# A change to a kernel

A Trainium2 kernel in raw Bass. Each change is traced through the code before it is run; then its result is given, and at the end why.

## The inputs

The reference program's inputs, by name, type and shape:

~~~text
L0_attn_x: float32 [16, 512, 128]
L0_attn_Wq: float32 [128, 128]
L0_attn_Wk: float32 [32, 128]
L0_attn_Wv: float32 [32, 128]
L0_attn_Wo: float32 [128, 128]
L0_attn_q_gain: float32 [16]
L0_attn_pair_mix: float32 [8, 2, 2]
L0_ffn_router_w: float32 [8, 128]
L0_ffn_w_gate: float32 [8, 256, 128]
L0_ffn_w_up: float32 [8, 256, 128]
L0_ffn_w_down: float32 [8, 128, 256]
~~~

## The kernel

This version passes the check below. Parts that the changes do not touch are left out, as marked.

~~~python
from contextlib import ExitStack
import concourse.bass as bass
import numpy as np
from concourse import mybir
F32 = mybir.dt.float32
F32R = mybir.dt.float32r
BF16 = mybir.dt.bfloat16
I32 = mybir.dt.int32
U32 = mybir.dt.uint32
ALU = mybir.AluOpType
ACT = mybir.ActivationFunctionType
AX = mybir.AxisListType
P = 128
SEQS, SEQ = 16, 512
DIM, HEADS, KV, HD = 128, 16, 4, 8
J = HEADS // KV
WIN = 32
CH = P // WIN
TPS = SEQ // P
NT = SEQS * TPS
TOK = SEQS * SEQ
QF, KF = HEADS * HD, KV * HD
RF = QF + KF
PF = 2 * RF + KF
EXP, FF = 8, 256
CAP = TOK + P
SLACK = EXP * (P - 1) // P
NB = 2 * NT + SLACK + 1
JITTER = 2.0 * 0.01
RT_OPS = 17
SPARE = 8
ROWS = EXP * CAP + SPARE * P
CELLS = SEQS * EXP
U = 8
RMS_EPS, LN_EPS = 1e-6, 1e-5
NEG = -1.7e38
assert NB % U == 0 and KF == WIN and QF == P
(L_XHAT, L_PROJ, L_RMS, L_TR, L_KBD, L_SMAX, L_ST, L_PV, L_OUT) = (2, 3, 4, 5, 6, 7, 8, 9, 10)
(L_WO, L_NB2, L_XN2, L_TX2, L_RT, L_RANK, L_SCAT) = (11, 12, 13, 14, 15, 17, 21)
PRO = 24
(B_LOAD, B_BT, B_GU, B_HT, B_DN, B_STORE) = (0, 2, 3, 4, 5, 6)
C_FIRST = 4
class At:
    def __init__(self, i, c):
        self.i, self.c = i, c
    def live(self, n):
        return not isinstance(self.i, int) or 0 <= U * self.i + self.c < n
    @property
    def n(self):
        return self.i * U + self.c
    def mod(self, m):
        return self.c % m
    def per(self, m):
        return self.i * (U // m) + self.c // m
def wait(eng, sem, value):
    if not isinstance(value, int) or value > 0:
        eng.wait_ge(sem, value)
def apart(eng, passed):
    eng.sem_inc(passed, 1)
def run(eng, chain, per, q, at=0):
    count = [at]
    def link(ins):
        count[0] += 1
        ins.then_inc(chain, 1)
        eng.wait_ge(chain, q * per + count[0])
    return link
def steps(eng, total, pro, end, body):
    for s in range(pro):
        body(lambda lag, s=s: At(s // U, s % U - lag))
    with eng.Fori(pro // U, end // U) as i:
        for u in range(U):
            body(lambda lag, u=u: At(i, u - lag))
    for s in range(end, total):
        body(lambda lag, s=s: At(s // U, s % U - lag))
def kernel_body(nc, x, w_proj, rope, gain, wo_self, wo_pair, mix_self, mix_pair, w_router,
                w_gu, w_dn, ident_in, ident16_in, kvmask_in, oneblk_in, smq_in, smk_in, stsel_in,
                stmask_in, tri_in, region_in, cells_in, out):
    xs_dram = nc.dram_tensor("expert_in", (ROWS, DIM), F32, kind="Internal").ap()
    ys_dram = nc.dram_tensor("expert_out", (NB * P, DIM), F32, kind="Internal").ap()
    v_dram = nc.dram_tensor("v_rows", (TOK, KF), F32, kind="Internal").ap()
    x_v = x.rearrange("(t p) d -> p t d", p=P)
    out_v = out.rearrange("(t p) d -> p t d", p=P)
    with ExitStack() as ctx:
        def sb(name, shape, dt=F32):
            return ctx.enter_context(nc.sbuf_tensor(name, shape, dt))
        def sem(name):
            return ctx.enter_context(nc.semaphore(name))
# ... lines 88 to 95 left out
        wdn = sb("wdn", [P, EXP, 2, DIM])
        ident, ident16 = sb("ident", [P, P]), sb("ident16", [P, P], BF16)
        kvmask = sb("kvmask", [P, 2, KV, WIN])
        oneblk = sb("oneblk", [P, KF])
# ... lines 100 to 103 left out
        region = sb("region", [P, EXP])
        cells = sb("cells", [P, 2 * CELLS + 2 + EXP + NB])
        zero = sb("zero", [P, DIM])
        xa = sb("xa", [P, NT, DIM])
        st1, mv1 = sb("st1", [P, TPS, 6]), sb("mv1", [P, 2, TPS, 2])
        ln1, rs1, nb1 = sb("ln1", [P, 2, TPS]), sb("rs1", [P, 2, TPS]), sb("nb1", [P, 2, TPS])
        st2, mv2 = sb("st2", [P, TPS, 6]), sb("mv2", [P, 2, TPS, 2])
        ln2, rs2, nb2 = sb("ln2", [P, 2, TPS]), sb("rs2", [P, 2, TPS]), sb("nb2", [P, 2, TPS])
        xh, xhT = sb("xh", [P, 4, DIM]), sb("xhT", [P, 4, P])
        sq, ss = sb("sq", [P, 4, RF]), sb("ss", [P, 4, RF // HD])
# ... lines 114 to 145 left out
        tabs, tail = sb("tabs", [1, 2 * P], I32), sb("tail", [1, EXP], I32)
        digits, packed = sb("digits", [1, NB // U, U]), sb("packed", [1, NB // U], I32)
        summed = sb("summed", [1, NB // U])
        xb, xbT = sb("xb", [P, 4, DIM]), sb("xbT", [P, 4, P])
        sil, h, hT = sb("sil", [P, 2, FF]), sb("h", [P, 4, FF]), sb("hT", [P, 4, FF])
        yb = sb("yb", [P, 4, DIM])
        ga = sb("ga", [P, 8, 2, DIM])
        acc, oo = sb("acc", [P, 2, DIM]), sb("oo", [P, 4, DIM])
        chb = ctx.enter_context(nc.psum_tensor("chb", [P, CH, 512], F32))
        pp, pv, tp, pm = (ctx.enter_context(nc.psum_tensor(n, [P, 512], F32))
                          for n in ("pp", "pv", "tp", "pm"))
        tp16 = tp[0:2 * CH * KV, P:P + P // 2].bitcast(BF16)
        LG, PREF, TOT = P, P + TPS * EXP, P + 2 * TPS * EXP
        c_attn, c_moe, c_mem, c_tab, c_zero = (sem(n) for n in (
            "const_attn", "const_moe", "const_mem", "const_tab", "const_zero"))
        passed = sem("passed")
        x_in, v_saved, v_in = sem("x_in"), sem("v_saved"), sem("v_in")
        chain, rt_chain, rk_chain, tb_chain = (sem(n) for n in ("dve_chain", "rt_chain", "rk_chain", "tb_chain"))
        rec_ok, mh_ok, acc_ok = sem("rec_ok"), sem("mh_ok"), sem("acc_ok")
        ln1_stats, act_ln, rstd1, nb1_ok = sem("ln1_stats"), sem("act_ln"), sem("rstd1"), sem("nb1_ok")
        ln2_stats, rstd2, nb2_ok = sem("ln2_stats"), sem("rstd2"), sem("nb2_ok")
        xh_ok, tx_done, xhT_ok, proj_done = sem("xh_ok"), sem("tx_done"), sem("xhT_ok"), sem("proj_done")
# ... lines 168 to 172 left out
        ty_done, yT_ok, wo_done, x2_ok = sem("ty_done"), sem("yT_ok"), sem("wo_done"), sem("x2_ok")
# ... lines 174 to 179 left out
        xb_in = [sem(f"xb_in{n}") for n in range(4)]
        yb_out = [sem(f"yb_out{n}") for n in range(4)]
        bt_done, xbT_ok, gu_done, sil_ok, h_ok = (sem(n) for n in ("bt_done", "xbT_ok", "gu_done", "sil_ok", "h_ok"))
# ... lines 183 to 186 left out
        bt_ps, dn_ps = (tp, pm), (pp, pv)
        block = ctx.enter_context(nc.Block())
        @block.sync
        def _(sp):
            def load_x(q):
                sp.dma_start(xa[:, bass.ds(q * TPS, TPS), :],
                             x_v[:, bass.ds(q * TPS, TPS), :]).then_inc(x_in, 16)
# ... lines 194 to 232 left out
            def addr(b):
                return sp.value_load(tabs[0:1, bass.ds(b, 1)], min_val=0, max_val=ROWS - P)
            def load(b):
                at = addr(b.n)
                wait(sp, bt_done, b.n - 3)
                sp.dma_start(xb[:, b.mod(4), :], xs_dram[bass.ds(at, P), :])\
                  .then_inc(xb_in[b.mod(4)], 16)
            def store(b):
                sp.wait_ge(yb_ok, b.n + 1)
                sp.dma_start(ys_dram[bass.ds(b.n * P, P), :], yb[:, b.mod(4), :])\
                  .then_inc(yb_out[b.mod(4)], 16)
            def slot(at, only=None):
                b = at(B_LOAD)
                if b.live(NB):
                    load(b)
                b = at(B_STORE)
                if b.live(NB):
                    store(b)
            def store_out(k, par):
                sp.wait_ge(comb_ok, k + 2)
                apart(sp, passed)
                sp.dma_start(out_v[:, bass.ds(k, 2), :], oo[:, 2 * par:2 * par + 2, :])\
                  .then_inc(stored[par], 16)
            def turn(i, first=None, second=None):
                for u in range(U):
                    slot(lambda lag, u=u: At(i, u - lag))
                    if u == 2 and second is not None:
                        store_out(second * TPS + 2, 1)
                    if u == 6 and first is not None:
                        store_out(first * TPS, 0)
            turn(0)
            with sp.Fori(1, C_FIRST) as i:
                turn(i)
            turn(C_FIRST, 0)
            with sp.Fori(C_FIRST + 1, NB // U) as i:
                turn(i, i - C_FIRST, i - C_FIRST - 1)
            for s in range(NB, NB + B_STORE):
                slot(lambda lag, s=s: At(s // U, s % U - lag))
            in_b = NB // U - C_FIRST
            store_out((in_b - 1) * TPS + 2, 1)
            with sp.Fori(in_b, SEQS) as m:
# ... lines 274 to 278 left out
        def _(act):
            for dst, src in ((ident, ident_in), (wp, w_proj), (tab, rope), (gn, gain), (wos, wo_self),
                             (wop, wo_pair), (mixs, mix_self), (mixp, mix_pair), (wr, w_router),
                             (ident16, ident16_in), (kvmask, kvmask_in), (oneblk, oneblk_in),
# ... lines 283 to 290 left out
            def step(at):
# ... lines 292 to 323 left out
                    if t.mod(4) == 0:
                        wait(act, v_saved, (t.per(4) - 1) * 16)
                    nc.scalar.copy(vtok[:, t.mod(8), :], pp[:, 2 * RF:PF]).then_inc(v_ok, 1)
                t = at(L_XHAT)
                if t.live(NT):
                    v, par = t.mod(4), t.mod(8) // 4
                    act.wait_ge(nb1_ok, t.per(4) + 1)
                    wait(act, tx_done, t.n - 3)
                    nc.scalar.activation(xh[:, v, :], xa[:, t.n, :], ACT.Identity, scale=rs1[:, par, v:v + 1],
                                         bias=nb1[:, par, v:v + 1]).then_inc(xh_ok, 1)
                t = at(L_KBD)
                if t.live(NT):
                    act.wait_ge(kbd_ok, t.n + 1)
                    nc.scalar.copy(kbdr[:, t.mod(4), :, :, :, :], kbd[:, t.mod(4), :, :, :, :]).then_inc(kbdr_ok, 1)
                for half in range(2):
                    t = at(L_XN2 + half)
                    if t.live(NT) and t.mod(4) == 3:
                        par = t.mod(8) // 4
                        act.wait_ge(nb2_ok, t.per(4) + 1)
                        wait(act, scat[par], t.per(8) * 2 * TPS * 16)
                        for v in (2 * half, 2 * half + 1):
                            last = nc.scalar.activation(xn2[:, TPS * par + v, :], xa[:, t.n - 3 + v, :], ACT.Identity,
                                                        scale=rs2[:, par, v:v + 1], bias=nb2[:, par, v:v + 1])
                        last.then_inc(xn2_ok, 1)
                for lag, u, stats, mv, ln, rs, done in ((1, 0, ln1_stats, mv1, ln1, rs1, rstd1),
                                                        (L_NB2, 3, ln2_stats, mv2, ln2, rs2, rstd2)):
                    t = at(lag)
                    if t.live(NT) and t.mod(4) == u:
                        par, q = t.mod(8) // 4, t.per(4)
                        act.wait_ge(stats, 2 * (q + 1))
                        nc.scalar.activation(ln[:, par, :], mv[:, par, :, 1], ACT.Ln, bias=LN_EPS).then_inc(done, 1)
                        act.wait_ge(done, 2 * q + 1)
                        nc.scalar.activation(rs[:, par, :], ln[:, par, :], ACT.Exp, scale=-0.5).then_inc(done, 1)
                t = at(L_ST)
                if t.live(NT):
                    r = t.mod(2)
                    wait(act, pv_done, t.n - 1)
                    for half in range(2):
                        act.wait_ge(st_done, 2 * t.n + half + 1)
                        if t.mod(4) == 0 and half == 0:
                            nc.scalar.activation(pT[:, r, 0, 0:P], chb[:, 0, 0:P], ACT.Exp)
                            last = nc.scalar.activation(pT[:, r, 1, :], chb[:, 1, 0:2 * P], ACT.Exp)
                        else:
                            two = slice(2 * half, 2 * half + 2)
                            last = nc.scalar.activation(pT[:, r, two, :], chb[:, two, 0:2 * P], ACT.Exp)
                        last.then_inc(exp_ok, 1)
                t = at(L_SMAX)
                if t.live(NT):
                    act.wait_ge(tm_done, t.n + 1)
                    wait(act, st_done, 2 * t.n - 2)
                    nc.scalar.copy(stmov[0:2 * CH * KV, t.mod(2), :, :],
                                   tp16.unsqueeze(1).to_broadcast([2 * CH * KV, 2, P])).then_inc(stm_ok, 1)
                t = at(L_OUT)
                if t.live(NT):
                    act.wait_ge(ty_done, t.n + 1)
                    wait(act, wo_done, t.n - 1)
                    nc.scalar.copy(yT[:, t.mod(2), :], tp[:, 2 * P:3 * P]).then_inc(yT_ok, 1)
                t = at(L_RT + 1)
                if t.live(NT) and t.mod(4) == 3:
                    act.wait_ge(dd_ok, t.per(4) + 1)
                    nc.scalar.activation(ee[:, :, :, :], dd[:, :, :, :], ACT.Exp).then_inc(ee_ok, 1)
                t = at(L_TX2)
                if t.live(NT) and t.mod(4) == 3:
                    act.wait_ge(tx2_done, t.per(4) + 1)
                    wait(act, lg_done, t.per(4))
                    nc.scalar.copy(xn2T[:, :, :], tp[:, :].rearrange("p (v n) -> p v n", v=TPS)).then_inc(xn2T_ok, 1)
            act.wait_ge(c_mem, 1)
            steps(act, NT + L_SCAT + 1, PRO, NT, step)
            def slot(at):
                b = at(B_BT)
                if b.live(NB):
                    act.wait_ge(bt_done, b.n + 1)
                    wait(act, gu_done, b.n - 3)
                    nc.scalar.copy(xbT[:, b.mod(4), :], bt_ps[b.mod(2)][:, 0:P]).then_inc(xbT_ok, 1)
                b = at(B_HT)
                if b.live(NB):
                    act.wait_ge(ht_done, b.n + 1)
                    wait(act, dn_done, b.n - 3)
                    nc.scalar.copy(hT[:, b.mod(4), :], chb[:, 2 + b.mod(2), 0:FF]).then_inc(hT_ok, 1)
                b = at(B_GU)
                if b.live(NB):
                    act.wait_ge(gu_done, b.n + 1)
                    wait(act, h_ok, b.n - 1)
                    nc.scalar.activation(sil[:, b.mod(2), :], chb[:, b.mod(2), 0:FF], ACT.Silu).then_inc(sil_ok, 1)
            act.preload_act_table_set("silu_and_others")
            steps(act, NB + B_STORE, U, NB, slot)
        @block.tensor
        def _(pe):
            pe.wait_ge(c_attn, 20 * 16)
            pe.wait_ge(c_mem, 3)
            def step(at):
                t = at(L_SMAX)
                if t.live(NT):
# ... lines 417 to 419 left out
                    for pair in range(2):
                        wait(pe, exp_ok, 2 * t.n - 3 + pair)
                        rows = slice(pair * 2 * WIN, (pair + 1) * 2 * WIN)
                        both_chunks = [(c, P if r == 0 and c == 0 else 2 * P) for c in (2 * pair, 2 * pair + 1)]
                        for c, w in both_chunks:
                            nc.tensor.matmul(chb[:, c, 0:w], smq[:, :], smk[:, 0:w], start=True, stop=False)
                        for c, w in both_chunks:
                            k = kbdr[rows, r, c % 2, :, :, :].rearrange("p a b c -> p (a b c)")
                            last = nc.tensor.matmul(chb[:, c, 0:w], qr[rows, r, :], k[:, 0:w],
                                                    start=False, stop=True)
                        last.then_inc(smax_done, 1)
                t = at(L_PROJ)
                if t.live(NT):
                    pe.wait_ge(xh_ok, t.n + 1)
                    b = at(L_TX2 + 1)
                    if b.live(NT) and b.mod(4) == 3:
                        pe.wait_ge(xn2T_ok, b.per(4) + 1)
                    b = at(L_OUT + 1)
                    if b.live(NT):
                        pe.wait_ge(yT_ok, b.n + 1)
                    b = at(L_SMAX + 1)
                    if b.live(NT):
                        pe.wait_ge(stm_ok, b.n + 1)
                    nc.tensor.transpose(tp[:, 0:P], xh[:, t.mod(4), :], ident[:, :]).then_inc(tx_done, 1)
                t = at(L_RT)
                if t.live(NT) and t.mod(4) == 3:
                    pe.wait_ge(xn2T_ok, t.per(4) + 1)
                    b = at(L_WO + 1)
                    if b.live(NT):
                        pe.wait_ge(x2_ok, b.n + 1)
                    b = at(L_RANK + 2)
                    if b.live(NT):
                        pe.wait_ge(rank_read, b.per(4) + 1)
                    for v in range(TPS):
                        last = nc.tensor.matmul(pm[:, LG + v * EXP:LG + (v + 1) * EXP], xn2T[:, v, :], wr[:, :],
                                                start=True, stop=True)
                    last.then_inc(lg_done, 1)
                t = at(L_WO)
                if t.live(NT):
                    pe.wait_ge(yT_ok, t.n + 1)
                    b = at(L_RANK + 1)
                    if b.live(NT) and b.mod(4) == 3:
                        pe.wait_ge(rank_read, b.per(4) + 1)
                    b = at(L_RT)
                    if b.live(NT) and b.mod(4) == 3:
                        pe.wait_ge(lg_read, b.per(4) + 1)
                    nc.tensor.matmul(pm[:, 0:DIM], yT[:, t.mod(2), :], wo[:, :], start=True, stop=True)\
                      .then_inc(wo_done, 1)
                t = at(L_PROJ)
                if t.live(NT):
                    pe.wait_ge(xhT_ok, t.n + 1)
                    wait(pe, t12_ok, t.n)
                    nc.tensor.matmul(pp[:, 0:PF], xhT[:, t.mod(4), :], wp[:, :], start=True, stop=True)\
                      .then_inc(proj_done, 1)
                t = at(L_ST)
                if t.live(NT):
# ... lines 476 to 479 left out
                    for pair in range(2):
# ... lines 481 to 485 left out
                        rows = slice(pair * 2 * WIN, (pair + 1) * 2 * WIN)
                        both_chunks = [(c, 1 if r == 0 and c == 0 else 2) for c in (2 * pair, 2 * pair + 1)]
                        for c, halves in both_chunks:
                            nc.tensor.matmul(chb[:, c, 0:halves * P], stsel[:, c, :], mov[:, 0:halves * P],
                                             start=True, stop=False)
                        for c, halves in both_chunks:
                            for half in range(halves):
                                last = nc.tensor.matmul(chb[:, c, half * P:(half + 1) * P], k[rows, c % 2, half, :],
                                                        qk[rows, r, 0:QF], start=False, stop=(half == halves - 1))
                        last.then_inc(st_done, 1)
                t = at(L_RANK)
                if t.live(NT) and t.mod(4) == 3:
                    pe.wait_ge(both_ok, t.per(4) + 1)
                    b = at(L_WO)
                    pe.wait_ge(x2_ok, b.n + 1 if b.live(NT) else NT)
                    pref = pm[:, PREF:PREF + TPS * EXP].rearrange("p (v e) -> p v e", v=TPS)
                    m = both[:, t.mod(8) // 4, :, :]
                    nc.tensor.matmul(pm[:, PREF:PREF + TPS * EXP], tri[:, 0, :], m.rearrange("p v e -> p (v e)"),
                                     start=True, stop=False, skip_group_check=True)
                    for v in range(TPS - 1):
                        n = TPS - 1 - v
                        nc.tensor.matmul(pref[:, v + 1:TPS, :], tri[:, 1, :],
                                         m[:, v, :].unsqueeze(1).to_broadcast([P, n, EXP]),
                                         start=False, stop=(v == TPS - 2), skip_group_check=True)
                    for v in range(TPS):
                        last = nc.tensor.matmul(pm[:, TOT:TOT + EXP], tri[:, 1, :], m[:, v, :], start=False,
                                                stop=(v == TPS - 1), skip_group_check=True)
                    last.then_inc(rank_done, 1)
                t = at(L_SMAX)
                if t.live(NT):
# ... lines 516 to 519 left out
                    else:
                        b = at(L_OUT + 1)
                        if b.live(NT):
                            pe.wait_ge(yT_ok, b.n + 1)
                    nc.tensor.transpose(tp16, mm[:, t.mod(2), :, :].rearrange("p a b -> p (a b)"), ident16[:, :])\
                      .then_inc(tm_done, 1)
                t = at(L_PV)
                if t.live(NT):
# ... lines 528 to 531 left out
                    for what in range(2):
                        for half in range(2):
                            for c in range(CH):
                                first = t.mod(4) == 0 and c == 0
                                if half == 1 and first:
                                    continue
                                if what == 1:
# ... lines 539 to 541 left out
                                else:
                                    lhs = vext[:, r, c - 1, :] if c else vext[:, r - 1, CH - 1, :]
                                last = nc.tensor.matmul(pv[c * WIN:(c + 1) * WIN, what * P:(what + 1) * P], lhs,
                                                        pT[:, t.mod(2), c, half * P:(half + 1) * P],
                                                        start=(half == 0), stop=(half == 1 or first),
# ... lines 547 to 549 left out
                if t.live(NT):
# ... lines 551 to 555 left out
                    if b.live(NT):
                        pe.wait_ge(yT_ok, b.n + 1)
                    nc.tensor.transpose(tp[:, 2 * P:3 * P], y[:, t.mod(2), :], ident[:, :]).then_inc(ty_done, 1)
                t = at(L_TX2)
                if t.live(NT) and t.mod(4) == 3:
                    par = t.mod(8) // 4
                    pe.wait_ge(xn2_ok, 2 * (t.per(4) + 1))
# ... lines 563 to 568 left out
                    for v in range(TPS):
                        last = nc.tensor.transpose(tp[:, v * P:(v + 1) * P], xn2[:, TPS * par + v, :], ident[:, :])
                    last.then_inc(tx2_done, 1)
            steps(pe, NT + L_SCAT + 1, PRO, NT, step)
            pe.wait_ge(cols_ok, 1)
            for n in range(4):
                last = nc.tensor.transpose(pm[0:1, n * P:(n + 1) * P], cols[:, n:n + 1], ident[:, :])
            last.then_inc(colsT_done, 1)
            pe.wait_ge(tabs_ok, 1)
            pe.wait_ge(c_moe, 32)
            def experts(i):
                return pe.value_load(packed[0:1, bass.ds(i, 1)], min_val=0, max_val=EXP ** U - 1)
            def slot(at, expert, load=None):
                b = at(B_GU)
                if b.live(NB):
                    e = expert(b)
                    pe.wait_ge(xbT_ok, b.n + 1)
                    wait(pe, h_ok, b.n - 1)
                    nc.tensor.matmul(chb[:, b.mod(2), :], xbT[:, b.mod(4), :], wgu[:, e, :],
                                     start=True, stop=True).then_inc(gu_done, 1)
                if load:
                    load()
                b = at(B_HT)
                if b.live(NB):
                    pe.wait_ge(h_ok, b.n + 1)
                    wait(pe, hT_ok, b.n - 1)
                    for k in range(2):
                        last = nc.tensor.transpose(chb[:, 2 + b.mod(2), k * P:(k + 1) * P],
                                                   h[:, b.mod(4), k * P:(k + 1) * P], ident[:, :])
                    last.then_inc(ht_done, 1)
                b = at(B_DN)
                if b.live(NB):
                    e = expert(b)
                    pe.wait_ge(hT_ok, b.n + 1)
                    wait(pe, yb_ok, b.n - 1)
                    for k in range(2):
                        last = nc.tensor.matmul(dn_ps[b.mod(2)][:, 0:DIM], hT[:, b.mod(4), k * P:(k + 1) * P],
                                                wdn[:, e, k, :], start=(k == 0), stop=(k == 1))
                    last.then_inc(dn_done, 1)
                b = at(B_BT)
                if b.live(NB):
                    pe.wait_ge(xb_in[b.mod(4)], (b.per(4) + 1) * 16)
                    wait(pe, xbT_ok, b.n - 1)
                    nc.tensor.transpose(bt_ps[b.mod(2)][:, 0:P], xb[:, b.mod(4), :], ident[:, :]).then_inc(bt_done, 1)
            def turn(i, first, second, upto=U):
                words = {}
                if first:
                    words[-1] = experts(i - 1)
                def expert(b):
                    return words[b.c // U] // EXP ** b.mod(U) % EXP
                def load():
                    words[0] = experts(i)
                for u in range(upto):
                    slot(lambda lag, u=u: At(i, u - lag), expert, load if second and u == 1 else None)
            turn(0, False, True)
            with pe.Fori(1, NB // U) as i:
                turn(i, True, True)
            turn(NB // U, True, False, B_STORE)
        @block.vector
        def _(dve):
            nc.vector.memset(qk[:, :, :], 0.0).then_inc(chain, 1)
            nc.vector.memset(zero[:, :], 0.0).then_inc(chain, 1)
            dve.wait_ge(chain, 2)
            nc.vector.memset(vext[:, :, :, :], 0.0).then_inc(c_mem, 1)
            dve.wait_ge(c_attn, 20 * 16)
            for u in range(TPS):
                for n in range(2):
                    nc.vector.tensor_tensor(tab[:, u, n, 0:QF], tab[:, u, n, 0:QF], gn[:, :], ALU.mult)
# ... lines 637 to 639 left out
            nc.vector.scalar_tensor_tensor(out=wo[:, :], in0=wos[:, :], scalar=mixs[:, 0:1], in1=wor[:, :],
                                           op0=ALU.mult, op1=ALU.add).then_inc(c_mem, 1)
            def stats(st, mv, t0, par, done, q):
                for v in range(TPS):
                    last = nc.vector.bn_stats(st[:, v, :], xa[:, t0 + v, :])
                last.then_inc(done, 1)
                dve.wait_ge(done, 2 * q + 1)
                apart(dve, passed)
                for v in range(TPS):
                    last = nc.vector.bn_aggr(mv[:, par, v, :], st[:, v, :])
                last.then_inc(done, 1)
            first_slot = cells[:, 0:CELLS]
            step_expert = cells[:, CELLS:2 * CELLS]
# ... lines 653 to 655 left out
            def over_experts(a):
                return a.unsqueeze(2).to_broadcast([P, TPS, EXP])
            def one_hot(link, k, par):
                link(nc.vector.scalar_tensor_tensor(
                    out=iw[:, :, :], in0=dd[:, k, :, :], scalar=0.0,
                    in1=order.unsqueeze(1).to_broadcast([P, TPS, EXP]), op0=ALU.is_ge, op1=ALU.mult))
                link(nc.vector.tensor_reduce(mi[:, :], iw[:, :, :], AX.X, ALU.max))
                link(nc.vector.tensor_tensor(oh[:, par, k, :, :], iw[:, :, :], over_experts(mi[:, :]), ALU.is_equal))
            def choose(t):
                q, par = t.per(4), t.mod(8) // 4
                link = run(dve, rt_chain, RT_OPS, q)
                dve.wait_ge(lg_read, q + 1)
                link(nc.vector.scalar_tensor_tensor(out=ab[:, :, :], in0=lg[:, :, :], scalar=-1.0,
                                                    in1=lg[:, :, :], op0=ALU.mult, op1=ALU.max))
                link(nc.vector.tensor_reduce(m12[:, 0, :], lg[:, :, :], AX.X, ALU.max))
                link(nc.vector.tensor_tensor(dd[:, 0, :, :], lg[:, :, :], over_experts(m12[:, 0, :]), ALU.subtract))
                one_hot(link, 0, par)
                link(nc.vector.scalar_tensor_tensor(out=ms[:, :, :], in0=oh[:, par, 0, :, :], scalar=NEG,
                                                    in1=lg[:, :, :], op0=ALU.mult, op1=ALU.add))
                link(nc.vector.tensor_reduce(m12[:, 1, :], ms[:, :, :], AX.X, ALU.max))
                wait(dve, ee_ok, q)
                nc.vector.tensor_tensor(dd[:, 1, :, :], ms[:, :, :], over_experts(m12[:, 1, :]), ALU.subtract)\
                  .then_inc(dd_ok, 1)
                dve.wait_ge(dd_ok, q + 1)
            def choose_more(t):
                q, par = t.per(4), t.mod(8) // 4
                link = run(dve, rt_chain, RT_OPS, q, 8)
                one_hot(link, 1, par)
                wait(dve, rank_done, q - 1)
                nc.vector.tensor_tensor(both[:, par, :, :], oh[:, par, 0, :, :], oh[:, par, 1, :, :], ALU.add)\
                  .then_inc(both_ok, 1)
                for k in range(2):
                    link(nc.vector.tensor_tensor(ff[:, k, :, :], ab[:, :, :], over_experts(m12[:, k, :]), ALU.max))
                link(nc.vector.scalar_tensor_tensor(out=ff[:, :, :, :], in0=ff[:, :, :, :], scalar=JITTER,
                                                    in1=dd[:, :, :, :], op0=ALU.mult, op1=ALU.add))
            def weigh(t):
                q, par = t.per(4), t.mod(8) // 4
                link = run(dve, rt_chain, RT_OPS, q, RT_OPS - 3)
                dve.wait_ge(ee_ok, q + 1)
                link(nc.vector.scalar_tensor_tensor(out=keep[:, :, :, :], in0=ff[:, :, :, :], scalar=0.0,
                                                    in1=ee[:, :, :, :], op0=ALU.is_ge, op1=ALU.mult))
                link(nc.vector.tensor_reduce(sums[:, :, :], keep[:, :, :, :], AX.X, ALU.add))
                link(nc.vector.reciprocal(w12[:, bass.ds(t.n - 3, TPS), :].rearrange("p v k -> p k v"), sums[:, :, :]))
            def slots(t):
                q, par = t.per(4), t.mod(8) // 4
                link = run(dve, rk_chain, 3, q)
                dve.wait_ge(rank_done, q + 1)
                nc.vector.tensor_tensor(base[:, q + 1, :], base[:, q, :], pm[:, TOT:TOT + EXP], ALU.add)
                nc.vector.tensor_tensor(rk[:, :, :], pm[:, PREF:PREF + TPS * EXP].rearrange("p (v e) -> p v e", v=TPS),
                                        base[:, q, :].unsqueeze(1).to_broadcast([P, TPS, EXP]), ALU.add)\
                  .then_inc(rank_read, 1)
                dve.wait_ge(rank_read, q + 1)
                link(nc.vector.tensor_tensor(prod[:, :, :, :], oh[:, par, :, :, :],
                                             rk[:, :, :].unsqueeze(1).to_broadcast([P, 2, TPS, EXP]), ALU.mult))
                link(nc.vector.tensor_reduce(slotf[:, :, :], prod[:, :, :, :], AX.X, ALU.add))
                link(nc.vector.tensor_copy(slot_all[:, q, :].rearrange("p (v k) -> p k v", k=2), slotf[:, :, :]))
                wait(dve, scat[par], t.per(8) * 2 * TPS * 16)
                nc.vector.tensor_copy(slot_r[:, par, :, :], slotf[:, :, :]).then_inc(slot_ok, 1)
            def step(at):
                t = at(L_RT)
                if t.live(NT) and t.mod(4) == 3:
                    dve.wait_ge(lg_done, t.per(4) + 1)
                    wait(dve, rt_chain, t.per(4) * RT_OPS)
# ... lines 719 to 721 left out
                if t.live(NT):
                    r = t.mod(2)
                    def chunk_max(c0, c1, halves):
                        src = chb[:, c0:c1, 0:halves * P].rearrange("p c (h g k) -> p c g h k", h=halves, g=KV)
                        dst = mx[:, r, c0 * KV:c1 * KV].rearrange("p (c g) -> p c g", g=KV)
                        return nc.vector.tensor_reduce(dst, src, AX.XY, ALU.max)
                    dve.wait_ge(smax_done, 2 * t.n + 1)
                    if t.mod(4) == 0:
                        chunk_max(0, 1, 1)
                        chunk_max(1, 2, 2).then_inc(max_ok, 1)
                    else:
                        chunk_max(0, 2, 2).then_inc(max_ok, 1)
                    dve.wait_ge(smax_done, 2 * t.n + 2)
                    chunk_max(2, 4, 2).then_inc(max_ok, 1)
                    dve.wait_ge(max_ok, 2 * t.n + 2)
                    wait(dve, tm_done, t.n - 1)
                    nc.vector.tensor_scalar(mm[:, r, 0, :], mx[:, r, :], -1.0, None, ALU.mult).then_inc(mh_ok, 1)
                    dve.wait_ge(mh_ok, t.n + 1)
                    nc.vector.scalar_tensor_tensor(out=mm[:, r, 1, :], in0=mx[:, r, :], scalar=-1.0,
                                                   in1=mm[:, r, 0, :], op0=ALU.mult, op1=ALU.subtract)\
                      .then_inc(mm_ok, 1)
                t = at(L_WO)
                if t.live(NT):
                    dve.wait_ge(wo_done, t.n + 1)
                    nc.vector.tensor_tensor(xa[:, t.n, :], xa[:, t.n, :], pm[:, 0:DIM], ALU.add).then_inc(x2_ok, 1)
                    if t.mod(4) == 3:
                        dve.wait_ge(x2_ok, t.n + 1)
                        apart(dve, passed)
                        stats(st2, mv2, t.n - 3, t.mod(8) // 4, ln2_stats, t.per(4))
                t = at(L_OUT)
                if t.live(NT):
                    dve.wait_ge(pv_done, t.n + 1)
                    nc.vector.transpose(nd[:, :], pv[:, 0:2 * P]).then_inc(nd_ok, 1)
                    dve.wait_ge(nd_ok, t.n + 1)
                    nc.vector.reciprocal(rec[:, :], nd[:, P:2 * P].rearrange("p (h d) -> p h d", d=HD)[:, :, 0])\
                      .then_inc(rec_ok, 1)
                    dve.wait_ge(rec_ok, t.n + 1)
                    wait(dve, ty_done, t.n - 1)
                    nc.vector.tensor_tensor(y[:, t.mod(2), :].rearrange("p (h d) -> p h d", d=HD),
                                            nd[:, 0:P].rearrange("p (h d) -> p h d", d=HD),
                                            rec[:, :].unsqueeze(2).to_broadcast([P, HEADS, HD]), ALU.mult)\
                      .then_inc(y_ok, 1)
                t = at(L_RT)
                if t.live(NT) and t.mod(4) == 3:
                    choose(t)
                t = at(L_RT + 1)
                if t.live(NT) and t.mod(4) == 3:
                    choose_more(t)
                t = at(L_RANK)
                if t.live(NT) and t.mod(4) == 3:
                    weigh(t)
                    slots(t)
                t = at(L_TR)
                if t.live(NT):
                    dve.wait_ge(t4_ok, t.n + 1)
                    wait(dve, st_done, 2 * t.n - 6)
                    wait(dve, kprev_ok, t.n - 2)
                    nc.vector.transpose(qk[:, t.mod(4), 0:RF], t4[:, t.mod(4), :]).then_inc(tr_ok, 1)
                t = at(L_PROJ)
                if t.live(NT):
                    r = t.mod(4)
                    dve.wait_ge(v_ok, t.n + 1)
                    wait(dve, t3_ok, t.n - 3)
                    nc.vector.tensor_tensor(t1[:, r, :], pp[:, 0:RF], tab[:, r, 0, :], ALU.mult)
                    nc.vector.tensor_tensor(t2[:, r, :], pp[:, RF:2 * RF], tab[:, r, 1, :], ALU.mult)\
                      .then_inc(t12_ok, 1)
                    dve.wait_ge(sq_ok, t.n + 1)
                    wait(dve, rms_ok, t.n - 3)
                    nc.vector.tensor_reduce(ss[:, r, :], sq[:, r, :].rearrange("p (h d) -> p h d", d=HD),
                                            AX.X, ALU.add).then_inc(ss_ok, 1)
                t = at(0)
                if t.live(NT) and t.mod(4) == 0:
                    dve.wait_ge(x_in, (t.per(4) + 1) * 16)
                    stats(st1, mv1, t.n, t.mod(8) // 4, ln1_stats, t.per(4))
                for lag, u, mv, rs, nb, ready, done in ((1, 0, mv1, rs1, nb1, rstd1, nb1_ok),
                                                        (L_NB2, 3, mv2, rs2, nb2, rstd2, nb2_ok)):
                    t = at(lag)
                    if t.live(NT) and t.mod(4) == u:
                        par = t.mod(8) // 4
                        dve.wait_ge(ready, 2 * (t.per(4) + 1))
                        nc.vector.scalar_tensor_tensor(out=nb[:, par, :], in0=mv[:, par, :, 0], scalar=-1.0,
                                                       in1=rs[:, par, :], op0=ALU.mult, op1=ALU.mult).then_inc(done, 1)
            steps(dve, NT + L_SCAT + 1, PRO, NT, step)
            link = run(dve, tb_chain, 0, 0)
            nc.vector.tensor_copy(tail[0:1, :], base[0:1, SEQS, :]).then_inc(tail_ok, 1)
            link(nc.vector.tensor_tensor(cnt[:, :], base[:, 1:, :].rearrange("p g e -> p (g e)"), first_slot,
                                         ALU.subtract))
            link(nc.vector.tensor_scalar(cnt_i[:, :], cnt[:, :], float(P - 1), None, ALU.add))
            link(nc.vector.tensor_scalar(cnt_i[:, :], cnt_i[:, :], P.bit_length() - 1, None, ALU.arith_shift_right))
            link(nc.vector.tensor_copy(cb[:, :], cnt_i[:, :]))
            nc.vector.memset(start[:, 0:EXP], 0.0)
            link(nc.vector.tensor_copy(start[:, EXP:CELLS], cb[:, 0:CELLS - EXP]))
            link(nc.vector.tensor_tensor(nblk[:, :], cb[:, :], start[:, :], ALU.subtract))
            def running(a, to, unit, op):
                shift, turn = unit, 0
                while shift < CELLS:
                    b = to[turn % 2]
                    nc.vector.tensor_copy(b[:, 0:shift], a[:, 0:shift])
                    link(nc.vector.tensor_tensor(b[:, shift:CELLS], a[:, shift:CELLS], a[:, 0:CELLS - shift], op))
                    a, shift, turn = b, 2 * shift, turn + 1
                return a
            ends = running(nblk, cum, 1, ALU.add)
            link(nc.vector.tensor_tensor(cnt[:, :], cb[:, :], ends[:, :], ALU.subtract))
            nc.vector.tensor_scalar(off[:, CELLS:CELLS + 1], ends[:, CELLS - 1:CELLS], -float(P), float(EXP * CAP),
                                    ALU.mult, ALU.add)
            link(nc.vector.scalar_tensor_tensor(out=off[:, 0:CELLS], in0=cnt[:, :], scalar=float(P), in1=first_slot,
                                                op0=ALU.mult, op1=ALU.add))
# ... lines 829 to 845 left out
            nc.vector.tensor_copy(tabs[0:1, :], pm[0:1, 0:2 * P])
            link(nc.vector.tensor_tensor(digits[0:1, :, :].rearrange("p i u -> p (i u)"), pm[0:1, 2 * P:2 * P + NB],
                                         powers, ALU.mult))
            link(nc.vector.tensor_reduce(summed[0:1, :], digits[0:1, :, :], AX.X, ALU.add))
# ... lines 850 to 862 left out
            def slot(at):
                b = at(B_GU)
                if b.live(NB):
                    dve.wait_ge(sil_ok, b.n + 1)
                    wait(dve, ht_done, b.n - 3)
                    nc.vector.tensor_tensor(h[:, b.mod(4), :], sil[:, b.mod(2), :], chb[:, b.mod(2), FF:2 * FF],
                                            ALU.mult).then_inc(h_ok, 1)
                b = at(B_DN)
                if b.live(NB):
                    dve.wait_ge(dn_done, b.n + 1)
                    wait(dve, yb_out[b.mod(4)], b.per(4) * 16)
                    nc.vector.tensor_copy(yb[:, b.mod(4), :], dn_ps[b.mod(2)][:, 0:DIM]).then_inc(yb_ok, 1)
            def combine(m, r):
                k = m * 8 + r
                dve.wait_ge(gath[r], (m + 1) * 32)
                wait(dve, comb_ok, k - 1)
                nc.vector.scalar_tensor_tensor(out=acc[:, r % 2, :], in0=ga[:, r, 0, :], scalar=w12[:, k, 0:1],
                                               in1=xa[:, k, :], op0=ALU.mult, op1=ALU.add).then_inc(acc_ok, 1)
                dve.wait_ge(acc_ok, k + 1)
                wait(dve, stored[r % 4 // 2], (m * 2 + r // 4) * 16)
                nc.vector.scalar_tensor_tensor(out=oo[:, r % 4, :], in0=ga[:, r, 1, :], scalar=w12[:, k, 1:2],
                                               in1=acc[:, r % 2, :], op0=ALU.mult, op1=ALU.add).then_inc(comb_ok, 1)
            def turn(i, m=None, half=0):
                for u in range(U):
                    slot(lambda lag, u=u: At(i, u - lag))
                    if m is not None and u % 2:
                        combine(m, half * TPS + u // 2)
            turn(0)
# ... lines 891 to 893 left out
            turn(C_FIRST + 1, 0, 1)
            in_b = (NB // U - C_FIRST) // 2
            with dve.Fori(1, in_b) as m:
                for half in range(2):
                    turn(m * 2 + C_FIRST + half, m, half)
            turn(NB // U - 1, in_b, 0)
            for s in range(NB, NB + B_STORE):
                slot(lambda lag, s=s: At(s // U, s % U - lag))
            for r in range(TPS, 2 * TPS):
                combine(in_b, r)
# ... lines 904 to 990 left out
def _constants():
# ... lines 992 to 997 left out
    rope = np.stack([np.concatenate([np.tile(m, (1, HEADS)), np.tile(m, (1, KV)) * HD ** 0.5], 1)
# ... lines 999 to 1002 left out
    spread = parity[:, :, None] * np.tile(kv, (CH, 1))[:, None, :]
# ... lines 1004 to 1006 left out
    smq[:WIN] = np.tile(np.eye(WIN), (1, J))
    smk[:WIN] = np.concatenate([np.tile(cur, (1, KV)), np.tile(old, (1, KV))], 1)
# ... lines 1009 to 1012 left out
    stsel[2 * CH * KV:2 * CH * KV + WIN] = np.tile(np.eye(WIN)[:, None, None, :], (1, CH, KV, 1))
    stmask = np.zeros((P - 2 * CH * KV, 2, P))
    stmask[:WIN] = np.stack([np.tile(cur.T, (1, J)), np.tile(old.T, (1, J))], 1)
    cell_e = np.tile(np.arange(EXP), SEQS)
# ... lines 1017 to 1033 left out
def kernel(**inputs):
# ... lines 1035 to 1040 left out
    for name, a in given.items():
        a = np.ascontiguousarray(a)
        arrays[name] = a
        args[name] = nc.dram_tensor(name, a.shape, mybir.dt.from_np(a.dtype), kind="ExternalInput").ap()
    out = nc.dram_tensor("out", (TOK, DIM), F32, kind="ExternalOutput").ap()
# ... lines 1046 to 1049 left out
~~~

## The check

Each version is built for the chip and then run in the instruction-level simulator with its race detector on. The run must end, and the outputs must be finite and agree with the reference within bounds. A version can fail by a data race, a semaphore race, a deadlock, NaN or inf, wrong values, a read of memory that it has not written, or a refusal by the build. The simulator fills memory that was never written with NaN and refuses most reads of bytes that still belong to an earlier tile.

## Change 1, to the kernel above

~~~diff
--- before.py
+++ after.py
@@ -36,7 +36,7 @@
 NEG = -1.7e38
 assert NB % U == 0 and KF == WIN and QF == P
 (L_XHAT, L_PROJ, L_RMS, L_TR, L_KBD, L_SMAX, L_ST, L_PV, L_OUT) = (2, 3, 4, 5, 6, 7, 8, 9, 10)
-(L_WO, L_NB2, L_XN2, L_TX2, L_RT, L_RANK, L_SCAT) = (11, 12, 13, 14, 15, 17, 21)
+(L_WO, L_NB2, L_XN2, L_TX2, L_RT, L_RANK, L_SCAT) = (11, 12, 13, 14, 15, 16, 20)
 PRO = 24
 (B_LOAD, B_BT, B_GU, B_HT, B_DN, B_STORE) = (0, 2, 3, 4, 5, 6)
 C_FIRST = 4
@@ -345,12 +345,13 @@
                             last = nc.scalar.activation(xn2[:, TPS * par + v, :], xa[:, t.n - 3 + v, :], ACT.Identity,
                                                         scale=rs2[:, par, v:v + 1], bias=nb2[:, par, v:v + 1])
                         last.then_inc(xn2_ok, 1)
-                for lag, u, stats, mv, ln, rs, done in ((1, 0, ln1_stats, mv1, ln1, rs1, rstd1),
-                                                        (L_NB2, 3, ln2_stats, mv2, ln2, rs2, rstd2)):
+                for lag, u, stats, per, mv, ln, rs, done in (
+                        (1, 0, ln1_stats, 2, mv1, ln1, rs1, rstd1),
+                        (L_NB2, 3, ln2_stats, TPS + 1, mv2, ln2, rs2, rstd2)):
                     t = at(lag)
                     if t.live(NT) and t.mod(4) == u:
                         par, q = t.mod(8) // 4, t.per(4)
-                        act.wait_ge(stats, 2 * (q + 1))
+                        act.wait_ge(stats, per * (q + 1))
                         nc.scalar.activation(ln[:, par, :], mv[:, par, :, 1], ACT.Ln, bias=LN_EPS).then_inc(done, 1)
                         act.wait_ge(done, 2 * q + 1)
                         nc.scalar.activation(rs[:, par, :], ln[:, par, :], ACT.Exp, scale=-0.5).then_inc(done, 1)
@@ -596,6 +597,11 @@
                         last = nc.tensor.transpose(chb[:, 2 + b.mod(2), k * P:(k + 1) * P],
                                                    h[:, b.mod(4), k * P:(k + 1) * P], ident[:, :])
                     last.then_inc(ht_done, 1)
+                b = at(B_BT)
+                if b.live(NB):
+                    pe.wait_ge(xb_in[b.mod(4)], (b.per(4) + 1) * 16)
+                    wait(pe, xbT_ok, b.n - 1)
+                    nc.tensor.transpose(bt_ps[b.mod(2)][:, 0:P], xb[:, b.mod(4), :], ident[:, :]).then_inc(bt_done, 1)
                 b = at(B_DN)
                 if b.live(NB):
                     e = expert(b)
@@ -605,11 +611,6 @@
                         last = nc.tensor.matmul(dn_ps[b.mod(2)][:, 0:DIM], hT[:, b.mod(4), k * P:(k + 1) * P],
                                                 wdn[:, e, k, :], start=(k == 0), stop=(k == 1))
                     last.then_inc(dn_done, 1)
-                b = at(B_BT)
-                if b.live(NB):
-                    pe.wait_ge(xb_in[b.mod(4)], (b.per(4) + 1) * 16)
-                    wait(pe, xbT_ok, b.n - 1)
-                    nc.tensor.transpose(bt_ps[b.mod(2)][:, 0:P], xb[:, b.mod(4), :], ident[:, :]).then_inc(bt_done, 1)
             def turn(i, first, second, upto=U):
                 words = {}
                 if first:
@@ -744,10 +745,6 @@
                 if t.live(NT):
                     dve.wait_ge(wo_done, t.n + 1)
                     nc.vector.tensor_tensor(xa[:, t.n, :], xa[:, t.n, :], pm[:, 0:DIM], ALU.add).then_inc(x2_ok, 1)
-                    if t.mod(4) == 3:
-                        dve.wait_ge(x2_ok, t.n + 1)
-                        apart(dve, passed)
-                        stats(st2, mv2, t.n - 3, t.mod(8) // 4, ln2_stats, t.per(4))
                 t = at(L_OUT)
                 if t.live(NT):
                     dve.wait_ge(pv_done, t.n + 1)
@@ -761,16 +758,6 @@
                                             nd[:, 0:P].rearrange("p (h d) -> p h d", d=HD),
                                             rec[:, :].unsqueeze(2).to_broadcast([P, HEADS, HD]), ALU.mult)\
                       .then_inc(y_ok, 1)
-                t = at(L_RT)
-                if t.live(NT) and t.mod(4) == 3:
-                    choose(t)
-                t = at(L_RT + 1)
-                if t.live(NT) and t.mod(4) == 3:
-                    choose_more(t)
-                t = at(L_RANK)
-                if t.live(NT) and t.mod(4) == 3:
-                    weigh(t)
-                    slots(t)
                 t = at(L_TR)
                 if t.live(NT):
                     dve.wait_ge(t4_ok, t.n + 1)
@@ -801,6 +788,31 @@
                         dve.wait_ge(ready, 2 * (t.per(4) + 1))
                         nc.vector.scalar_tensor_tensor(out=nb[:, par, :], in0=mv[:, par, :, 0], scalar=-1.0,
                                                        in1=rs[:, par, :], op0=ALU.mult, op1=ALU.mult).then_inc(done, 1)
+                t = at(L_WO)
+                if t.live(NT):
+                    q, v = t.per(4), t.mod(4)
+                    wait(dve, ln2_stats, q * (TPS + 1))
+                    dve.wait_ge(x2_ok, t.n + 1)
+                    apart(dve, passed)
+                    nc.vector.bn_stats(st2[:, v, :], xa[:, t.n, :]).then_inc(ln2_stats, 1)
+                    if v == 3:
+                        dve.wait_ge(ln2_stats, (TPS + 1) * q + TPS)
+                        apart(dve, passed)
+                        for n in range(TPS):
+                            last = nc.vector.bn_aggr(mv2[:, t.mod(8) // 4, n, :], st2[:, n, :])
+                        last.then_inc(ln2_stats, 1)
+                t = at(L_RT)
+                if t.live(NT) and t.mod(4) == 3:
+                    choose(t)
+                t = at(L_RT + 1)
+                if t.live(NT) and t.mod(4) == 3:
+                    choose_more(t)
+                t = at(L_RANK)
+                if t.live(NT) and t.mod(4) == 3:
+                    slots(t)
+                t = at(L_RT + 2)
+                if t.live(NT) and t.mod(4) == 3:
+                    weigh(t)
             steps(dve, NT + L_SCAT + 1, PRO, NT, step)
             link = run(dve, tb_chain, 0, 0)
             nc.vector.tensor_copy(tail[0:1, :], base[0:1, SEQS, :]).then_inc(tail_ok, 1)
~~~

### Trace

1. The diff in order.
 - Constants: `L_RANK` goes 17 to 16 and `L_SCAT` 21 to 20. Every `at(L_RANK...)` and `at(L_SCAT...)` moves, as does the total in `steps`.
 - ScalarE: the wait on `ln2_stats` becomes 5 per group of four tiles, while `ln1_stats` stays at 2.
 - TensorE, expert `slot`: the `B_BT` transpose moves before `B_DN` (banks `tp`/`pm` against `pp`/`pv`, semaphores `bt_done`, `xbT_ok`).
 - VectorE: grouped `stats(st2, ...)` is removed. `choose`, `choose_more`, `weigh` and `slots` leave the middle of the step.
 - VectorE, end of step: one `bn_stats` per tile into `st2`, four `bn_aggr` into `mv2` on the last tile, then `choose`, `choose_more`, `slots`, and `weigh` at `L_RT + 2` = 17.

2. Range of the pipeline loop. The total is 64 + 20 + 1 = 85. The prologue is steps 0 to 23, the Fori covers 24 to 63, and the rest 64 to 84. Inside the Fori, `live` returns True for every lag. At s = 24 the largest new lag, 20, gives tile 4, and at s = 63 lag 0 gives tile 63. All are in range. Group 15's ranking, tile 63, comes at 63 + 16 = 79, and its `weigh` at 80, both below 85.

3. `ln2_stats` counts. Group q, tiles v = 0..3, adds four increments from `bn_stats`, giving 5q+4, and the last `bn_aggr` gives 5q+5. For q = 0 the aggregation waits for 4 and ScalarE waits for 5. For q = 1 the first `bn_stats` waits for 5, then the counts run 6, 7, 8, 9, with aggregation at 10. For q = 15 the end is 80. All increments come from VectorE, and the value 5q+5 is reachable only after all four statistics, since the aggregation follows the wait for 5q+4. The Trainium skill says a same-engine read after write is not made safe by the drain; here `dve.wait_ge(ln2_stats, (TPS + 1) * q + TPS)` supplies the wait.

4. Could `st2` or `mv2` be overwritten early? Slot v of `st2` is rewritten in group q+1 after `wait(dve, ln2_stats, q * (TPS + 1))`, which covers the old aggregation. `mv2` alternates on parity: group 0 is written at step 14, read by ScalarE's Ln and by the `nb2` operation at step 15, and its half returns at step 22. VectorE waited for `rstd2` at step 15, after the Ln finished. The read of `xa[:, t.n, :]` follows `dve.wait_ge(x2_ok, t.n + 1)`. No hazard remains in this pair.

5. Who waits for products of the moved VectorE blocks? TensorE, in the `L_RT` block at step s = 4q + 3 + 15 = 4q + 18, has
 `b = at(L_RANK + 2)` / `if b.live(NT):` / `pe.wait_ge(rank_read, b.per(4) + 1)`.
 This block is printed and no hunk touches it. There is no `mod(4)` condition on b. Does the shift of `L_RANK` alter the group that is named?

6. Before the change the lag was 19. At s = 18, b is tile -1 and not live. At s = 22, b is tile 3, group 0, so the wait is for 1; ranking of group 0 stood at step 3 + 17 = 20, before it. In general b = 4q - 1, the previous group.

7. After the change the lag is 18. At s = 18, `At(2, 2 - 18)` has c = -16 and n = 16 - 16 = 0. `0 <= 0 < 64` holds, so it is live. `per(4)` is 2*2 + (-16)//4 = 4 - 4 = 0. TensorE therefore waits for `rank_read` >= 1 at step 18. In general b = 4q, its own group q, for q + 1. At s = 26 (q = 2, inside the Fori) b is tile 8 and the wait is for 3, the same shape.

8. Who raises `rank_read` to 1? The only printed increment is in `slots`, on the `rk` tensor_tensor. `slots(t)` runs on VectorE at `at(L_RANK)` with mod 3: tile 3, step 3 + 16 = 19. Before it stands `dve.wait_ge(rank_done, q + 1)`, so `rank_done` >= 1 is needed.

9. Who raises `rank_done`? It is `last.then_inc(rank_done, 1)` in TensorE's `L_RANK` block, also for tile 3, at step 19. That lies after the step 18 wait in TensorE's instruction stream. A wait on the TensorE sequencer holds everything behind it, the step 19 matmuls included. The cycle is: TensorE step 18 waits for `rank_read` 1, VectorE `slots` waits for `rank_done` 1, and `rank_done` needs TensorE step 19. Nothing printed breaks it. No preload of `rank_read` is visible, and as a count of reads done it would have no reason for one: the passing code's `rank_read` wait at s = 22 is met by the group 0 read itself.

10. The other wait tied to the constant: TensorE's `L_WO` block uses `b = at(L_RANK + 1)` with mod 3, now lag 17. Tile 3 falls at step 20 and the wait is for 1, after ranking at 19. That one alone would be satisfiable. The fault belongs to the `+ 2` line only.

11. Order within step 19, had it been reached. `choose_more` (lag 16) sets `both_ok` before `slots` on VectorE. TensorE's rank block waits for `both_ok` and for the current `L_WO` tile's `x2_ok`, which VectorE raises earlier in the step. `choose` needs `lg_read` from the early part of the step. `weigh` at step 20 uses chain positions 15 to 17 after `choose_more` reached 14, and the next `choose` is at step 22. These orders are coherent.

12. Expert `slot` order. The transpose for block s-2 needs `xb_in` and `xbT_ok` n-1; the load for block b waits for `bt_done` n-3, from an earlier slot. The down matmul uses `pp`/`pv`, the transpose `tp`/`pm`, so no bank is shared. The `bt_ps` bank is reused only after `xbT_ok` of block n-2. The swap adds no cycle, and this phase is not reached anyway.

13. Could a race be met first? Before step 18 the changed accesses are the per-tile statistics and aggregation of group 0 and the first three statistics of group 1, whose ordering was closed in steps 3 and 4. The router blocks on VectorE first run at step 18. Scatter lines are partly left out, but scatter of group 0 needs `slot_ok`, which never comes.

14. Weighing. The stall at TensorE's prologue step 18 depends on no timing and occurs on every schedule: with `L_RANK` = 16, `at(L_RANK + 2)` names the group whose ranking TensorE has yet to issue. No earlier fault was found. The forecast is a deadlock.

Verdict before the run: it deadlocks (chance of passing: 3 in 100).

### Result

The version deadlocked.

~~~text
DeadlockException: Deadlock detected!
simulate(): machine quiescent with 24 timeline(s) still parked — deadlock:
  Core 0: PE waits for DVE, DVE waits for PE.
  The program has branches, so an instruction said to be still to come may never run.
  Core 0: PE is stuck at I-3558 (Matmult, kernel.py:455): rank_read (Sem162) is 0 and must be >= 1. DVE I-6428 (TensorTensor, kernel.py:705) would add 1, but comes 65 instructions after I-6318, where DVE is stuck; 7 more instructions would add to it.
  Core 0: DVE is stuck at I-6318 (TensorCopy, kernel.py:720): lg_done (Sem156) is 0 and must be >= 1. PE I-3561 (Matmult, kernel.py:455) would add 1, but comes 3 instructions after I-3558, where PE is stuck; 7 more instructions would add to it.
~~~

## Trying a fix

Steps 7 to 9 of the trace found this: PE's I-3558 is the step 18 `rank_read` wait, and DVE's `lg_done` wait needs I-3561 behind it. The repair must name the previous group's last tile again, lag 19, now `L_RANK + 3`; `L_RANK + 1` needs no change.

~~~diff
--- before.py
+++ after.py
@@ -449,5 +449,5 @@
                     if b.live(NT):
                         pe.wait_ge(x2_ok, b.n + 1)
-                    b = at(L_RANK + 2)
+                    b = at(L_RANK + 3)
                     if b.live(NT):
                         pe.wait_ge(rank_read, b.per(4) + 1)
~~~

At step 18 lag 19 gives tile -1, so no wait; at step 22 it gives tile 3 and count 1, which `slots` supplies at step 19. Inside the loop and at step 78 the wait likewise names the previous group. The protection of `pm` is kept. The moved statistics, `weigh` and expert transpose now run for the first time; their counts agree on paper. Left-out scatter lines, shifted by `L_SCAT`, are the main remaining risk. Chance of passing: 86 in 100.

The patched version passed the check.

The run confirms that lag 19 ends the deadlock; the patched version was not run on a chip. It cures the fault and gives up nothing of the change. The try's "must" is too strict: in this block lags 19 to 22 all name a tile of the previous group and give the same count. The try's "moved statistics" that "now run for the first time" is false for group 0, whose `bn_stats` and `bn_aggr` ran at steps 11 to 14 of the failing run, and for tiles 4 to 6, whose `bn_stats` ran at steps 15 to 17. The scatter risk was guessed from left-out lines. No run tested the expert `slot` swap alone.

## Why change 1 failed

The deciding rule comes from the code and the message: a wait placed in an engine's stream before the work that leads to its own increment cannot be met.

Before the change, lag 19 made `at(L_RANK + 2)` name the previous group, whose ranking TensorE had already issued. The Trainium skill's page on debugging hangs names an unsatisfiable set of semaphore waits as a cause of a hang, so a chip would hang too.

The trace in hindsight. The forecast was right, and steps 5 to 9 decided it.

Step 9 gives a cycle that the code does contain, but its leg "VectorE `slots` waits for `rank_done` 1" is not where VectorE parked. VectorE does not reach `slots`: it stops at the start of step 18, waiting for `lg_done`, which TensorE raises only after its own stuck wait. That leg comes from the message; steps 7 to 9, to which the try credits it, do not name it.

The pass of the patched version agrees with what steps 3 and 4 say of `ln2_stats`, step 11 of `weigh` and step 12 of the expert slot order, for the simulator only.

To carry over. When a pipeline lag constant is changed, recompute every wait that uses an offset from it, such as `at(L_RANK + 2)`, also in the blocks the diff leaves alone. For each live trip, the first one included, check that the increment it needs does not depend on an instruction behind the wait in the same engine's stream.
